# A change to a kernel

A Trainium2 kernel in raw Bass. Each change is traced through the code before it is run; then its result is given, and at the end why.

## The inputs

From the reference program:

~~~python
kernel_name = 'mk_decoder_preln_d1_seqx_r8_c8e0a4'
~~~

The reference program's inputs, by name, type and shape:

~~~text
x: float32 [32, 128, 128]
ctx_768: float32 [32, 128, 96]
L0_attn_Wh: float32 [128, 128]
L0_attn_bh: float32 [128]
L0_attn_Wq: float32 [128, 128]
L0_attn_bq: float32 [128]
L0_attn_Wk: float32 [128, 128]
L0_attn_bk: float32 [128]
L0_attn_Wv: float32 [128, 128]
L0_attn_bv: float32 [128]
L0_attn_beta: float32 [128]
L0_attn_ln_w: float32 [128]
L0_attn_ln_b: float32 [128]
L0_attn_Wo: float32 [128, 128]
L0_attn_bo: float32 [128]
L0_xattn_Wq: float32 [128, 1024]
L0_xattn_Wk: float32 [96, 1024]
L0_xattn_Wv: float32 [96, 1024]
L0_xattn_Wo: float32 [1024, 128]
L0_xattn_bo: float32 [128]
L0_ffn_gate_w: float32 [128, 8]
L0_ffn_sh_gate: float32 [128, 256]
L0_ffn_sh_up: float32 [128, 256]
L0_ffn_sh_down: float32 [256, 128]
L0_ffn_rt_gate: float32 [8, 128, 256]
L0_ffn_rt_up: float32 [8, 128, 256]
L0_ffn_rt_down: float32 [8, 256, 128]
~~~

## The kernel

This version passes the check below. Parts that the changes do not touch are left out, as marked.

~~~python
import itertools
from contextlib import ExitStack
import concourse.bass as bass
from concourse import mybir
F32 = mybir.dt.float32
F32R = mybir.dt.float32r
BF16 = mybir.dt.bfloat16
I32 = mybir.dt.int32
ALU = mybir.AluOpType
ACT = mybir.ActivationFunctionType
AX = mybir.AxisListType
P = 128
class Ring:
    def __init__(self, banks, ready, emptied):
        self.banks, self.ready, self.emptied = banks, ready, emptied
        self.order, self.engine, self.nth, self.index = [], [], [], {}
        self.claimed = 0
    def add(self, name, engine):
        self.index[name] = len(self.order)
        self.nth.append(self.engine.count(engine) + 1)
        self.order.append(name)
        self.engine.append(engine)
    def bank(self, name):
        return self.banks[self.index[name] % len(self.banks)]
    def made(self, name):
        return self.ready, self.index[name] + 1
    def freed(self, name):
        k = self.index[name]
        return self.emptied[self.engine[k]], self.nth[k]
    def tenant(self, name):
        k = self.index[name]
        assert k == self.claimed, (name, self.order[self.claimed])
        self.claimed += 1
        return self.order[k - len(self.banks)] if k >= len(self.banks) else None
# ... lines 35 to 37 left out
def decoder_layer(nc, x, ctx_in, Wh, bh, Wq, bq, Wk, bk, Wv, bv, beta, ln_w, ln_b, Wo, bo,
                  XWq, XWk, XWv, XWo, Xbo, gate_w, sh_gate, sh_up, sh_down, rt_gate, rt_up, rt_down,
                  r_scratch, routed, out):
    B, S, D = x.shape
    DE = ctx_in.shape[2]
    INNER = XWq.shape[1]
    DH = 64
    XH = INNER // DH
    AH = 16
    E, _, I = rt_gate.shape
    GB = 4
    NG = B // GB
    NC = 4
    NK = INNER // P
# ... lines 52 to 62 left out
    with ctx:
        def sb(name, shape, dt=F32):
            return ctx.enter_context(nc.sbuf_tensor(name, shape, dt))
        def sem(name):
            return ctx.enter_context(nc.semaphore(name))
# ... lines 68 to 70 left out
        wq_hi = sb("wq_hi", [P, D], F32R)
        wq_lo = sb("wq_lo", [P, D], F32R)
        wkvh_hi = sb("wkvh_hi", [P, 3 * D], F32R)
        wkvh_lo = sb("wkvh_lo", [P, 3 * D], F32R)
        wo = sb("wo", [P, D])
        bq_col = sb("bq_col", [P, 1])
# ... lines 77 to 90 left out
        ctx_nat = sb("ctx_nat", [P, GB, DE])
        ctxT_hi = sb("ctxT_hi", [DE, 2, GB * S], F32R)
        ctxT_lo = sb("ctxT_lo", [DE, 2, GB * S], F32R)
        xn2T_hi = sb("xn2T_hi", [P, 2, GB * S], F32R)
        xn2T_lo = sb("xn2T_lo", [P, 2, GB * S], F32R)
        x1b = sb("x1b", [P, 2, GB, D])
        xn = sb("xn", [P, GB, D])
        xnT_hi = sb("xnT_hi", [P, GB * S], F32R)
        xnT_lo = sb("xnT_lo", [P, GB * S], F32R)
        qsT = sb("qsT", [P, GB * S])
        kvm = sb("kvm", [P, GB, KVW])
        rden1 = sb("rden1", [P, GB, AH])
        x1 = sb("x1", [P, GB, D])
# ... lines 104 to 107 left out
        qT = sb("qT", [P, 2, NK, 2 * S])
# ... lines 109 to 113 left out
        mneg = sb("mneg", [P, 2, XH])
        den = sb("den", [P, 2, XH])
        rden = sb("rden", [P, 2, XH])
        gate = sb("gate", [P, E])
        sh_gu_hi = sb("sh_gu_hi", [P, 2 * I], F32R)
        sh_gu_lo = sb("sh_gu_lo", [P, 2 * I], F32R)
        sh_dn = sb("sh_dn", [P, I // P, D])
        before = sb("before", [P, P], BF16)
# ... lines 122 to 124 left out
        x2 = sb("x2", [P, 2, GB, D])
# ... lines 126 to 129 left out
        h3 = sb("h3", [P, GB, D])
        h3T = sb("h3T", [P, GB * S])
        h3T_hi = sb("h3T_hi", [P, GB * S], F32R)
        h3T_lo = sb("h3T_lo", [P, GB * S], F32R)
# ... lines 134 to 137 left out
        score = sb("score", [P, 2, GB])
        act3 = sb("act3", [P, I // P, GB * S])
        rank = sb("rank", [P, GB, E])
# ... lines 141 to 152 left out
        part = sb("part", [1, E, E])
        tiles_to = sb("tiles_to", [1, E])
        taken = sb("taken", [1, E + 1])
        first = sb("first", [1, E + 1])
# ... lines 157 to 165 left out
        xin, hkv, attn, hw, hb = [s1_work[:, a:b] for a, b in zip(ends, ends[1:])]
        xin = xin.rearrange("p (a b n) -> p a b n", a=2, b=GB)
        hkv, attn, hw, hb = [v.rearrange("p (b n) -> p b n", b=GB) for v in (hkv, attn, hw, hb)]
        rt_gu = s1_work[:, 0:E * 2 * I]
        x1n = xn
        gT = qsT
# ... lines 172 to 184 left out
        bank = [ctx.enter_context(nc.psum_tensor(f"bank{i}", [P, 512], F32)) for i in range(8)]
# ... lines 186 to 201 left out
        xT_hi = sem("xT_high_part")
        h3_hi = sem("ffn_input_high_part")
# ... lines 204 to 210 left out
        hi_in = [sem("ctxT_high_part"), sem("x1T_high_part")]
# ... lines 212 to 217 left out
        exp_done = sem("exp_done")
# ... lines 219 to 243 left out
        act_done = sem("activation_done")
# ... lines 245 to 262 stand in the diff
        POOL_S1 = {(0, 0): "rstd of x", (0, 1): "normalise x", (1, 1): "gate terms",
                   (1, 3): "rstd of attention", (2, 3): "rstd of x1", (3, 0): "normalise x1",
                   (3, 3): "residual"}
        PE_F = {(1, 3): "turn h", (2, 0): "logits", (2, 2): "rank", (2, 1): "gate and up 0",
                (5, 0): "gate and up 1", (5, 1): "down"}
        ACT_F = {(1, 3): "copy h^T", (2, 0): "score", (2, 1): "tanh 0", (5, 0): "tanh 1"}
        DVE_F = {(1, 1): "normalise", (1, 3): "h^T low", (2, 0): "route", (2, 2): "rows", (2, 1): "activate 0",
                 (5, 0): "activate 1", (5, 1): "shared"}
# ... lines 271 to 279 left out
        MOVED.update({
# ... lines 281 to 285 left out
                 (1, "project second pair"): (-1, 1), (1, "second pair"): (-1, 1)})
        def steps_at(table_, starts, n, b):
            return [(g, step) for g, a in enumerate(starts) for (slot, beat), step in table_.items()
# ... lines 289 to 309 stand in the diff
            early = [("k", pair, i) for pair, i in EARLY_K.get((n, b), ())]
            part = "k" if n % 2 else "q"
            pair = (n + 3) // 2 if n % 2 else (n + 2) // 2
            return early + [(part, pair, b)] * ((2 if part == "k" else 0) <= pair < B // 2)
        def v_of(n, b):
            if (n, b) == (-4, 1):
                return [(0, 0), (0, 1)]
            return [(n + 1, b // 2)] * (b % 2 and 0 < n + 1 < B)
        def qk_engine(part, pair, i):
# ... lines 319 to 325 stand in the diff
                for m, half in v_of(n, b):
# ... lines 327 to 358 stand in the diff
            def load_x(g):
# ... lines 360 to 382 left out
            sp.dma_start(gate[:], gate_w).then_inc(wm_in, 16)
            sp.dma_start(rawgu[:, 0:I], sh_gate).then_inc(wm_in, 16)
            sp.dma_start(rawgu[:, I:], sh_up).then_inc(wm_in, 16)
            sp.dma_start(sh_dn[:], sh_down.rearrange("(k p) n -> p k n", p=P)).then_inc(wm_in, 16)
# ... lines 387 to 398 stand in the diff
            sp.dma_start(gu_v[:, :, I:], rt_up.rearrange("e h i -> h e i")).then_inc(wr_in, 16)
            sp.wait_ge(s_ready, 4 * (B - 2))
# ... lines 401 to 422 left out
        def _(pool):
# ... lines 424 to 426 left out
            def normalise(dst, src, k, c, g):
                pool.wait_ge(rstd_in[k], g + 1)
                nc.gpsimd.tensor_tensor(dst, src, spread(mv[:, k, :, 0], 2, D), ALU.subtract).then_inc(centred[c], 1)
                pool.wait_ge(centred[c], g)
                nc.gpsimd.tensor_tensor(dst, dst, spread(rstd[:, k], 2, D), ALU.mult).then_inc(normed[k], 1)
            def s1(g, step):
# ... lines 433 to 444 stand in the diff
# ... lines 445 to 452 left out
            def ffn(g, step):
                if step == "rstd":
                    pool.wait_ge(x2_in, g + 1)
                    nc.gpsimd.tensor_tensor(rstd3[:], var3[:], neg_half[:], ALU.pow).then_inc(rstd3_in, 1)
                if step == "record":
                    if g >= 2:
                        pool.wait_ge(routed_in[g % 2], 16 * GB * (g // 2))
                    pool.wait_ge(score_in, g + 1)
                    nc.gpsimd.tensor_tensor(record[:, g % 2, :, 0:D], h3[:], spread(score[:, 1], 2, D), ALU.mult)\
                        .then_inc(rec_h, 1)
                    nc.gpsimd.iota(record[:, g % 2, :, 2 * D].bitcast(I32), [[S, GB]], base=GB * S * g,
                                   channel_multiplier=1).then_inc(rec_t, 1)
                if step.startswith("scatter"):
                    pool.wait_ge(rows_in, g + 1)
                    pool.wait_ge(rec_x, g + 1)
                    pool.wait_ge(rec_h, g + 1)
                    pool.wait_ge(rec_t, g + 1)
                    b = int(step[-1])
                    pool.indirect_dma_start(
                        routed, bass.IndirectOffsetOnAxis(ap=row_i[:, g % 2, b:b + 1], axis=0),
                        record[:, g % 2, b, :], None).then_inc(routed_in[g % 2], 16)
# ... lines 474 to 547 left out
        def _(dve):
# ... lines 549 to 567 left out
            def made(ring, name):
                dve.wait_ge(*ring.made(name))
                return ring.bank(name)
            def s1(g, step):
                if step == "stats of x":
                    dve.wait_ge(x_in[g % 2], 16 * (g // 2 + 1))
                    stats_of(0, xin[:, g % 2])
                    if g == 0:
# ... lines 576 to 578 left out
                        nc.vector.tensor_tensor(wkvh_lo[:], rawkvh, wkvh_hi[:].bitcast(F32), ALU.subtract)
# ... lines 580 to 606 stand in the diff
                        for j in range(2):
                            last = nc.vector.tensor_tensor(
# ... lines 609 to 616 stand in the diff
# ... lines 617 to 622 left out
                if step == "gating, second half":
                    dve.wait_ge(rstd_in[1], g + 1)
                    for b in range(GB):
                        last = nc.vector.scalar_tensor_tensor(out=attn[:, b, :], in0=attn[:, b, :],
                                                              scalar=rstd[:, 1, b:b + 1], in1=hb[:, b, :],
# ... lines 628 to 642 stand in the diff
                    stats_of(2, x1)
                    if g == 0:
# ... lines 645 to 660 stand in the diff
                        last = nc.vector.tensor_scalar(h3[:, b, :], x2[:, g % 2, b, :], mv3[:, g % 2, b, 0:1],
# ... lines 662 to 719 stand in the diff
                cols = slice(8 * j, 8 * j + 8)
                nc.vector.reciprocal(rden[:, m % 2, cols], den[:, m % 2, cols]).then_inc(rec_done, 1)
# ... lines 722 to 791 left out
            for n in range(FIRST, B):
                for b in range(NC):
                    if b == 0 and live(n):
                        reciprocal(n, 1)
                    if (n, b) == (B - 1, 0):
# ... lines 797 to 811 stand in the diff
                        dve.wait_ge(w_hi, 1)
                        nc.vector.tensor_tensor(xwk_lo[:], rawk, xwk_hi[:].bitcast(F32), ALU.subtract)\
# ... lines 814 to 827 left out
                    for g, step in steps_at(DVE_S1, S1_AT, n, b):
                        if g == 0 and step == "first pair":
                            dve.wait_ge(consts, CONSTS_BIAS)
                        if g == 0 and step == "mask":
# ... lines 832 to 843 stand in the diff
                if j >= 3:
                    dve.wait_ge(dn_ready, j - 2)
                nc.vector.scalar_tensor_tensor(out=act4[:, j % 3], in0=tanh4[:, j % 2], scalar=1.0, in1=ps[:, 0:I],
                                               op0=ALU.add, op1=ALU.mult).then_inc(act_half, 1)
# ... lines 848 to 857 left out
            for j in range(TILES + 3):
# ... lines 859 to 866 left out
                if j in TABLE_STEPS:
                    if j == TABLE_STEPS[0]:
                        dve.wait_ge(*r2.freed((NG - 1, "k")))
                    second_table(TABLE_STEPS.index(j))
        @block.scalar
        def _(act):
            def made(ring, name):
                act.wait_ge(*ring.made(name))
# ... lines 875 to 911 stand in the diff
                nc.scalar.copy(probT[:, m % 2, c * 512:(c + 1) * 512], made(r1, ("T", m, c))[:])\
                    .then_inc(r1.emptied["act"], 1)
            def empty_PV(m, j):
                nc.scalar.copy(oT[:, m % 2, j * 512:(j + 1) * 512], made(r1, ("PV", m, j))[:])\
                    .then_inc(r1.emptied["act"], 1)
# ... lines 917 to 936 left out
            nc.scalar.copy(wq_hi[:], rawq1).then_inc(w1_hi, 1)
            for n in range(FIRST, B):
                for b in range(NC):
                    if (n, b) == (-1, 2):
                        act.wait_ge(wm_in, 16 * 4)
# ... lines 942 to 947 stand in the diff
                        if m == 0:
                            empty_v(m, half)
                    for piece in qk_of(n, b):
# ... lines 951 to 957 stand in the diff
                        empty_PV(n - 1, 1)
                    for g, step in steps_at(ACT_S1, S1_AT, n, b):
# ... lines 960 to 1003 left out
        def _(pe):
            def claim(ring, name):
                tenant = ring.tenant(name)
                if tenant is not None:
                    pe.wait_ge(*ring.freed(tenant))
                return ring.bank(name)
            def product3(ps, w_hi_, w_lo_, t_hi, t_lo):
# ... lines 1011 to 1089 stand in the diff
                    for b in range(1, GB):
                        for c in range(b):
                            last = pe.matmul(ps[:, b * E:(b + 1) * E], ones16[:], onehot[:, c, :],
                                             start=False, stop=(b == GB - 1 and c == b - 1))
# ... lines 1094 to 1108 stand in the diff
                    pe.wait_ge(*r1.freed(("q", pair, 2)))
# ... lines 1110 to 1121 stand in the diff
            def turn_probs(m, c):
                ps = claim(r1, ("T", m, c))
                pe.wait_ge(norm_done, NC * m + c + 1)
# ... lines 1125 to 1139 left out
            def out_product(m):
# ... lines 1141 to 1147 left out
                last.then_inc(r1.ready, 1)
            def make_qk(part, pair, i):
                ps = claim(r1, (part, pair, i))
# ... lines 1151 to 1157 stand in the diff
                    w = slice((2 * i + c) * P, (2 * i + c + 1) * P)
# ... lines 1159 to 1165 left out
                last.then_inc(r1.ready, 1)
            def make_v(m, half):
                ps = claim(r1, ("v", m, half))
# ... lines 1169 to 1175 stand in the diff
            def stay_awake(count):
# ... lines 1177 to 1180 left out
            for n in range(FIRST, B):
                for b in range(NC):
                    if (n, b) == (-4, 2):
# ... lines 1184 to 1191 stand in the diff
                        make_qk(*piece)
# ... lines 1193 to 1198 stand in the diff
                    if b == 2 and live(n - 1):
# ... lines 1200 to 1207 left out
            def vacate(name):
                pe.wait_ge(*r1.freed(name))
# ... lines 1210 to 1217 left out
            for j in range(TILES + 3):
                if j == 1:
                    out_product(B - 1)
                if j < TILES:
# ... lines 1222 to 1224 left out
                    pe.transpose(bank[0][:, 0:P], rec[:, j % RING, 0:D], ident[:]).then_inc(ft_ready, 1)
# ... lines 1226 to 1235 stand in the diff
                        pe.wait_ge(act_done, j - 3)
# ... lines 1237 to 1243 left out
                    held[j] = expert_of(j)
# ... lines 1245 to 1250 stand in the diff
                        pe.wait_ge(y_done, j - 4)
# ... lines 1252 to 1284 left out
~~~

## The check

Each version is built for the chip and then run in the instruction-level simulator with its race detector on. The run must end, and the outputs must be finite and agree with the reference within bounds. A version can fail by a data race, a semaphore race, a deadlock, NaN or inf, wrong values, a read of memory that it has not written, or a refusal by the build. The simulator fills memory that was never written with NaN and refuses most reads of bytes that still belong to an earlier tile.

## Change 1, to the kernel above

~~~diff
--- before.py
+++ after.py
@@ -245,18 +245,18 @@
         w4_in = sem("tile_weights_copied")
         dn_ready = sem("down_ready")
         y_done = sem("y_done")
-        def score_bank(m, c):
-            return bank[(NC * m + c) % 3]
-        r1 = Ring(bank[3:6], sem("r1_made"), {"act": sem("r1_emptied_act"), "dve": sem("r1_emptied_dve")})
-        r2 = Ring(bank[6:8], sem("r2_made"), {"act": sem("r2_emptied_act"), "dve": sem("r2_emptied_dve")})
+        score_bank = bank[0:NC]
+        r1 = Ring(bank[NC:], sem("r1_made"), {"act": sem("r1_emptied_act"), "dve": sem("r1_emptied_dve"),
+                                             "s1_act": sem("s1_emptied_act"), "s1_dve": sem("s1_emptied_dve"),
+                                             "ffn": sem("ffn_emptied_dve")})
         FIRST, LAST = -7, B
         S1_AT = [FIRST] + [GB * g - 6 for g in range(1, NG)]
         F_AT = [GB * g + GB for g in range(NG - 1)]
         PE_S1 = {(0, 2): "turn x", (0, 3): "project first pair", (1, 0): "project second pair",
                  (1, 1): "project q", (1, 2): "k^T v", (1, 3): "q k^T v", (2, 2): "turn gated",
-                 (2, 0): "turn context", (2, 3): "output", (3, 2): "turn x1"}
+                 (2, 1): "turn context", (2, 3): "output", (3, 2): "turn x1"}
         ACT_S1 = {(0, 2): "copy x^T", (1, 1): "sigmoids", (2, 2): "copy gated^T",
-                  (2, 0): "context high", (3, 2): "x1^T high"}
+                  (2, 1): "context high", (3, 2): "x1^T high"}
         DVE_S1 = {(0, 0): "stats of x", (0, 2): "x^T low", (0, 3): "first pair", (1, 0): "second pair", (1, 2): "mask",
                   (1, 3): "attention", (2, 0): "gating, first half", (2, 1): "gating, second half",
                   (2, 1.5): "context low", (2, 3): "x1", (3, 2): "x1^T low"}
@@ -289,21 +289,21 @@
                     if MOVED.get((g, step), (a + slot, int(beat))) == (n, b)]
         PE_TAIL = {3: ["turn h"], 4: ["logits"], 5: ["gate and up 0"], 6: ["rank"], 7: ["gate and up 1"],
                    9: ["down"]}
-        ACT_TAIL = {3: ["copy h^T"], 4: ["score"], 5: ["tanh 0"], 7: ["tanh 1"]}
+        ACT_TAIL = {3: ["copy h^T"], 5: ["score", "tanh 0"], 7: ["tanh 1"]}
         DVE_TAIL = {2: ["normalise"], 3: ["h^T low"], 4: ["route"], 5: ["activate 0"], 6: ["rows"], 7: ["activate 1"],
                     9: ["shared"]}
         POOL_TAIL = {1: ["rstd"], 6: ["record"], 9: ["scatter 0"], 10: ["scatter 1"], 11: ["scatter 2"],
                      12: ["scatter 3"]}
         TABLE_STEPS = (7, 8, 10)
         END_STEPS = range(8, 8 + E)
-        S1_BANKS = {"turn x": [(0, "dve")], "project first pair": [(1, "dve"), (2, "dve")],
-                    "project second pair": [(3, "dve"), (4, "dve")], "project q": [(5, "act")],
-                    "k^T v": [(6, "dve"), (7, "dve")], "q k^T v": [(8, "dve"), (9, "dve")],
-                    "turn gated": [(10, "act")], "output": [(11, "dve")], "turn context": [(13, "dve")],
-                    "turn x1": [(12, "dve")]}
-        F_BANKS = {"turn h": [("h", "dve")], "logits": [("l", "dve")],
-                   "gate and up 0": [("g0", "dve"), ("u0", "dve")], "rank": [("k", "dve")],
-                   "gate and up 1": [("g1", "dve"), ("u1", "dve")], "down": [("d", "dve")]}
+        S1_BANKS = {"turn x": [(0, "s1_dve")], "project first pair": [(1, "s1_dve"), (2, "s1_dve")],
+                    "project second pair": [(3, "s1_dve"), (4, "s1_dve")], "project q": [(5, "s1_act")],
+                    "k^T v": [(6, "s1_dve"), (7, "s1_dve")], "q k^T v": [(8, "s1_dve"), (9, "s1_dve")],
+                    "turn gated": [(10, "s1_act")], "output": [(11, "s1_dve")], "turn context": [(13, "s1_dve")],
+                    "turn x1": [(12, "s1_dve")]}
+        F_BANKS = {"turn h": [("h", "ffn")], "logits": [("l", "ffn")],
+                   "gate and up 0": [("g0", "ffn"), ("u0", "ffn")], "rank": [("k", "ffn")],
+                   "gate and up 1": [("g1", "ffn"), ("u1", "ffn")], "down": [("d", "ffn")]}
         EARLY_K = {(-6, 3): ((0, 0),), (-5, 0): ((0, 1), (0, 2)), (-5, 1): ((0, 3), (1, 0), (1, 1)), (-5, 3): ((1, 2),),
                    (-4, 1): ((1, 3),)}
         def qk_of(n, b):
@@ -319,7 +319,7 @@
             return "act" if i % 2 or (part == "k" and pair < 2) else "dve"
         def live(m):
             return 0 <= m < B
-        for n in range(FIRST, LAST + 1):
+        for n in range(FIRST, LAST):
             for b in range(NC):
                 if live(n):
                     r1.add(("T", n, b), "act")
@@ -327,32 +327,38 @@
                     r1.add(("v", m, half), "dve" if m else "act")
                 for piece in qk_of(n, b):
                     r1.add(piece, qk_engine(*piece))
+                for g, step in steps_at(PE_F, F_AT, n, b):
+                    if step == "gate and up 1":
+                        for u, engine in F_BANKS[step]:
+                            r1.add((g, u), engine)
                 if b == 0 and live(n - 1):
                     r1.add(("PV", n - 1, 0), "act")
                     r1.add(("PV", n - 1, 1), "act")
                 if b == 2 and live(n - 1):
                     r1.add(("out", n - 1), "dve")
-                for g, step in steps_at(PE_F, F_AT, n, b):
-                    if step == "gate and up 1":
-                        for u, engine in F_BANKS[step]:
-                            r2.add((g, u), engine)
                 for g, step in steps_at(PE_S1, S1_AT, n, b):
                     for u, engine in S1_BANKS[step]:
-                        r2.add((g, u), engine)
+                        r1.add((g, u), engine)
                 for g, step in steps_at(PE_F, F_AT, n, b):
                     if step != "gate and up 1":
                         for u, engine in F_BANKS[step]:
-                            r2.add((g, u), engine)
+                            r1.add((g, u), engine)
+        r1.add(("PV", B - 1, 0), "act")
+        r1.add(("PV", B - 1, 1), "act")
+        r1.add(("out", B - 1), "dve")
+        r2 = Ring([r1.bank(("PV", B - 1, 0)), r1.bank(("PV", B - 1, 1))], sem("r2_made"), {"ffn": sem("r2_emptied_dve")})
         for step in itertools.chain.from_iterable(PE_TAIL.values()):
             for u, engine in F_BANKS[step]:
                 r2.add((NG - 1, u), engine)
+        def ffn_ring(g):
+            return r2 if g == NG - 1 else r1
         CONSTS_FIRST = 3
         CONSTS_BIAS = CONSTS_FIRST + 3
         CONSTS_S1 = CONSTS_BIAS + D // AH
         CONSTS = CONSTS_S1 + 14
         TABLE_1, TAILS, TABLE_2 = 15, 16, 27
-        gu_bank = [bank[2], r1.bank(("PV", B - 1, 0)), r1.bank(("PV", B - 1, 1))]
-        down_bank = [bank[1], r1.bank(("out", B - 1))]
+        gu_bank = score_bank[1:]
+        down_bank = [r1.bank(("T", B - 1, NC - 1)), r1.bank(("out", B - 1))]
         block = ctx.enter_context(nc.Block())
         @block.sync
         def _(sp):
@@ -387,12 +393,12 @@
             sp.wait_ge(consts, CONSTS)
             sp.dma_start(routed[E * REGION:E * REGION + P, :], blank[:]).then_inc(blank_in, 16)
             for g in range(1, NG):
-                sp.wait_ge(*r2.made((g - 1, 13)))
+                sp.wait_ge(*r1.made((g - 1, 13)))
                 load_ctx(g)
                 if g + 1 < NG:
                     sp.wait_ge(x1_in, g)
                     load_x(g + 1)
-            sp.wait_ge(*r2.made((NG - 1, 10)))
+            sp.wait_ge(*r1.made((NG - 1, 10)))
             sp.wait_ge(x1_in, NG)
             gu_v = rt_gu.rearrange("p (e c) -> p e c", e=E)
             sp.dma_start(gu_v[:, :, 0:I], rt_gate.rearrange("e h i -> h e i")).then_inc(wr_in, 16)
@@ -433,12 +439,12 @@
                 if step == "rstd of x":
                     rstd_of(0, g)
                 if step == "normalise x" and g > 0:
-                    pool.wait_ge(*r2.made((g - 1, 12)))
+                    pool.wait_ge(*r1.made((g - 1, 12)))
                     normalise(xn[:], xin[:, g % 2], 0, 0, g)
                 if step == "normalise x1" and g > 0:
                     normalise(x1n[:], x1[:], 2, 1, g)
                 if step == "gate terms":
-                    pool.wait_ge(*r2.freed((g, 4)))
+                    pool.wait_ge(*r1.freed((g, 4)))
                     nc.gpsimd.tensor_tensor(hw[:], hkv[:, :, 0:D], spread(lnw_bc[:], 1, GB), ALU.mult)
                     nc.gpsimd.tensor_tensor(hb[:], hkv[:, :, 0:D], spread(lnb_bc[:], 1, GB), ALU.mult)\
                         .then_inc(gate_in, 1)
@@ -580,27 +586,27 @@
                         nc.vector.tensor_tensor(wq_lo[:], rawq1, wq_hi[:].bitcast(F32), ALU.subtract)\
                             .then_inc(w1_lo, 1)
                 if step == "x^T low":
-                    ps = made(r2, (g, 0))
+                    ps = made(r1, (g, 0))
                     dve.wait_ge(xT_hi, g + 1)
                     nc.vector.tensor_tensor(xnT_lo[:], ps[:], xnT_hi[:].bitcast(F32), ALU.subtract)\
-                        .then_inc(r2.emptied["dve"], 1)
+                        .then_inc(r1.emptied["s1_dve"], 1)
                 if step in ("first pair", "second pair"):
                     for u in ((1, 2) if step == "first pair" else (3, 4)):
-                        ps = made(r2, (g, u))
+                        ps = made(r1, (g, u))
                         if u == 1 and g > 0:
                             dve.wait_ge(gate_in, g)
                         nc.vector.tensor_tensor(hkv[:, u - 1, 0:3 * D], ps[:, 0:3 * D], b_hkv[:], ALU.add)\
-                            .then_inc(r2.emptied["dve"], 1)
+                            .then_inc(r1.emptied["s1_dve"], 1)
                 if step == "mask":
                     for u in (6, 7):
-                        ps = made(r2, (g, u))
+                        ps = made(r1, (g, u))
                         for j in range(2):
                             last = nc.vector.tensor_tensor(kvm[:, 2 * (u - 6) + j, :],
                                                            ps[:, j * KVW:(j + 1) * KVW], head_mask[:], ALU.mult)
-                        last.then_inc(r2.emptied["dve"], 1)
+                        last.then_inc(r1.emptied["s1_dve"], 1)
                 if step == "attention":
                     for u in (8, 9):
-                        ps = made(r2, (g, u))
+                        ps = made(r1, (g, u))
                         v = ps[:, 0:2 * KVW].rearrange("p (b n) -> p b n", n=KVW)
                         b0 = 2 * (u - 8)
                         link(nc.vector.reciprocal(rden1[:, b0:b0 + 2, :], v[:, :, D:KVW]))
@@ -609,8 +615,8 @@
                                 attn[:, b0 + j, :].rearrange("p (m h) -> p m h", h=AH),
                                 v[:, j, 0:D].rearrange("p (m h) -> p m h", h=AH),
                                 spread(rden1[:, b0 + j, :], 1, D // AH), ALU.mult)
-                        last.then_inc(r2.emptied["dve"], 1)
-                    dve.wait_ge(*r2.freed((g, 9)))
+                        last.then_inc(r1.emptied["s1_dve"], 1)
+                    dve.wait_ge(*r1.freed((g, 9)))
                     stats_of(1, attn)
                 if step == "gating, first half":
                     dve.wait_ge(stat_in[1], g + 1)
@@ -628,15 +634,15 @@
                                                               op0=ALU.mult, op1=ALU.add)
                     last.then_inc(normed[1], 1)
                 if step == "x1":
-                    ps = made(r2, (g, 11))
+                    ps = made(r1, (g, 11))
                     if g == 0:
                         dve.wait_ge(wl_in, 16 * 4)
                     else:
                         dve.wait_ge(x1b_in, g)
                     t = ps[:].rearrange("p (b n) -> p b n", n=D)
                     nc.vector.tensor_tensor(x1[:], t, spread(bo_bc[:], 1, GB), ALU.add)\
-                        .then_inc(r2.emptied["dve"], 1)
-                    dve.wait_ge(*r2.freed((g, 11)))
+                        .then_inc(r1.emptied["s1_dve"], 1)
+                    dve.wait_ge(*r1.freed((g, 11)))
                     nc.vector.scalar_tensor_tensor(out=x1[:], in0=x1[:], scalar=0.0, in1=xin[:, g % 2],
                                                    op0=ALU.max, op1=ALU.add).then_inc(x1_in, 1)
                     dve.wait_ge(x1_in, g + 1)
@@ -645,16 +651,17 @@
                         s1(1, "stats of x")
                         normalise_first(x1n, x1, 2)
                 if step == "context low":
-                    ps = made(r2, (g, 13))
+                    ps = made(r1, (g, 13))
                     dve.wait_ge(hi_in[0], g + 1)
                     nc.vector.tensor_tensor(ctxT_lo[:, g % 2], ps[0:DE, :], ctxT_hi[:, g % 2].bitcast(F32),
-                                            ALU.subtract).then_inc(r2.emptied["dve"], 1)
+                                            ALU.subtract).then_inc(r1.emptied["s1_dve"], 1)
                 if step == "x1^T low":
-                    ps = made(r2, (g, 12))
+                    ps = made(r1, (g, 12))
                     dve.wait_ge(hi_in[1], g + 1)
                     nc.vector.tensor_tensor(xn2T_lo[:, g % 2], ps[:], xn2T_hi[:, g % 2].bitcast(F32),
-                                            ALU.subtract).then_inc(r2.emptied["dve"], 1)
+                                            ALU.subtract).then_inc(r1.emptied["s1_dve"], 1)
             def ffn(g, step):
+                ring = ffn_ring(g)
                 if step == "normalise":
                     dve.wait_ge(rstd3_in, g + 1)
                     for b in range(GB):
@@ -662,58 +669,58 @@
                                                        rstd3[:, b:b + 1], ALU.subtract, ALU.mult)
                     last.then_inc(h3_in, 1)
                 if step == "h^T low":
-                    ps = made(r2, (g, "h"))
+                    ps = made(ring, (g, "h"))
                     dve.wait_ge(h3_hi, g + 1)
                     nc.vector.tensor_tensor(h3T_lo[:], ps[:], h3T_hi[:].bitcast(F32), ALU.subtract)\
-                        .then_inc(r2.emptied["dve"], 1)
+                        .then_inc(ring.emptied["ffn"], 1)
                 if step == "route":
-                    ps = made(r2, (g, "l"))
+                    ps = made(ring, (g, "l"))
                     lg = ps[:, 0:GB * E].rearrange("p (b e) -> p b e", e=E)
                     nc.vector.tensor_reduce(top[:], lg, AX.X, ALU.max).then_inc(top_in, 1)
                     dve.wait_ge(top_in, g + 1)
                     nc.vector.tensor_tensor(found[:], lg, spread(top[:], 2, E), ALU.is_equal)\
-                        .then_inc(r2.emptied["dve"], 1)
-                    dve.wait_ge(*r2.freed((g, "l")))
+                        .then_inc(ring.emptied["ffn"], 1)
+                    dve.wait_ge(*ring.freed((g, "l")))
                     link(nc.vector.tensor_tensor(found[:], found[:], expert_m[:], ALU.mult))
                     link(nc.vector.tensor_reduce(pick[:], found[:], AX.X, ALU.min))
                     nc.vector.tensor_tensor(onehot[:], expert_m[:], spread(pick[:], 2, E), ALU.is_equal)\
                         .then_inc(oh_in, 1)
                 if step in ("activate 0", "activate 1"):
                     k = int(step[-1])
-                    gps = r2.bank((g, f"g{k}"))
+                    gps = ring.bank((g, f"g{k}"))
                     dve.wait_ge(tanh_in, 2 * g + k + 1)
                     nc.vector.scalar_tensor_tensor(out=act3[:, k, :], in0=act3[:, k, :], scalar=1.0, in1=gps[:],
-                                                   op0=ALU.add, op1=ALU.mult).then_inc(r2.emptied["dve"], 1)
-                    ups = made(r2, (g, f"u{k}"))
-                    dve.wait_ge(*r2.freed((g, f"g{k}")))
+                                                   op0=ALU.add, op1=ALU.mult).then_inc(ring.emptied["ffn"], 1)
+                    ups = made(ring, (g, f"u{k}"))
+                    dve.wait_ge(*ring.freed((g, f"g{k}")))
                     nc.vector.scalar_tensor_tensor(out=act3[:, k, :], in0=act3[:, k, :], scalar=0.5, in1=ups[:],
-                                                   op0=ALU.mult, op1=ALU.mult).then_inc(r2.emptied["dve"], 1)
+                                                   op0=ALU.mult, op1=ALU.mult).then_inc(ring.emptied["ffn"], 1)
                 if step == "rows":
                     dve.wait_ge(score_t, g + 1)
                     nc.vector.tensor_scalar(score[:, 1, :], score[:, 0, :], 0.5, 0.5, ALU.mult, ALU.add)\
                         .then_inc(score_in, 1)
-                    ps = made(r2, (g, "k"))
+                    ps = made(ring, (g, "k"))
                     link(nc.vector.tensor_tensor(rank[:], ps[:, 0:GB * E].rearrange("p (b e) -> p b e", e=E),
                                                  spread(next_row[:], 1, GB), ALU.add))
                     nc.vector.tensor_tensor(next_row[:], ps[:, GB * E:GB * E + E], next_row[:], ALU.add)\
-                        .then_inc(r2.emptied["dve"], 1)
+                        .then_inc(ring.emptied["ffn"], 1)
                     link(nc.vector.tensor_tensor(rank[:], rank[:], onehot[:], ALU.mult))
                     link(nc.vector.tensor_reduce(row_f[:], rank[:], AX.X, ALU.add))
                     if g >= 2:
                         dve.wait_ge(routed_in[g % 2], 16 * GB * (g // 2))
                     nc.vector.tensor_copy(row_i[:, g % 2, :], row_f[:]).then_inc(rows_in, 1)
                 if step == "shared":
-                    ps = made(r2, (g, "d"))
+                    ps = made(ring, (g, "d"))
                     if g >= 2:
                         dve.wait_ge(routed_in[g % 2], 16 * GB * (g // 2))
                     nc.vector.tensor_tensor(record[:, g % 2, :, D:2 * D], ps[:].rearrange("p (b n) -> p b n", n=D),
-                                            x2[:, g % 2], ALU.add).then_inc(r2.emptied["dve"], 1)
-                    dve.wait_ge(*r2.freed((g, "d")))
+                                            x2[:, g % 2], ALU.add).then_inc(ring.emptied["ffn"], 1)
+                    dve.wait_ge(*ring.freed((g, "d")))
                     dve.sem_inc(rec_x, 1)
             def row_max(m, c):
                 dve.wait_ge(s_ready, NC * m + c + 1)
                 nc.vector.tensor_reduce(mneg[:, m % 2, c * NC:(c + 1) * NC],
-                                        score_bank(m, c)[:].rearrange("p (h k) -> p h k", k=S), AX.X, ALU.max,
+                                        score_bank[c][:].rearrange("p (h k) -> p h k", k=S), AX.X, ALU.max,
                                         negate=True).then_inc(max_done, 1)
             def reciprocal(m, j):
                 dve.wait_ge(exp_done, NC * m + 2 * j + 2)
@@ -797,15 +804,21 @@
                         fill_first_table()
                     if b == 2 and live(n + 1):
                         reciprocal(n + 1, 0)
-                    if b % 2 == 0 and live(n + 1):
-                        row_max(n + 1, b)
-                        row_max(n + 1, b + 1)
+                    if b == 2 and live(n + 1):
+                        row_max(n + 1, 2)
+                        row_max(n + 1, 3)
                     for m, half in v_of(n, b):
                         if m > 0:
                             empty_v(m, half)
                     for piece in qk_of(n, b):
                         if qk_engine(*piece) == "dve":
                             empty_qk(*piece)
+                    for g, step in steps_at(DVE_F, F_AT, n, b):
+                        if step == "activate 1":
+                            ffn(g, step)
+                    if b == 0 and live(n + 1):
+                        row_max(n + 1, 0)
+                        row_max(n + 1, 1)
                     if b == 2 and live(n - 1):
                         residual(n - 1)
                     if (n, b) == (FIRST + 1, 1):
@@ -832,12 +845,13 @@
                             dve.wait_ge(consts, CONSTS_S1)
                         s1(g, step)
                     if (n, b) == (B - 2, 0):
-                        dve.wait_ge(*r2.freed((NG - 2, "k")))
+                        dve.wait_ge(*r1.freed((NG - 2, "k")))
                         first_table()
                     for g, step in steps_at(DVE_F, F_AT, n, b):
                         if g == 0 and step == "route":
                             dve.wait_ge(consts, CONSTS)
-                        ffn(g, step)
+                        if step != "activate 1":
+                            ffn(g, step)
             def activate(j):
                 dve.wait_ge(gu_tanh, j + 1)
                 ps = gu_bank[j % 3]
@@ -875,37 +889,38 @@
                 return ring.bank(name)
             def s1(g, step):
                 if step == "copy x^T":
-                    nc.scalar.copy(xnT_hi[:], made(r2, (g, 0))[:]).then_inc(xT_hi, 1)
+                    nc.scalar.copy(xnT_hi[:], made(r1, (g, 0))[:]).then_inc(xT_hi, 1)
                 if step == "sigmoids":
-                    act.wait_ge(*r2.freed((g, 4)))
+                    act.wait_ge(*r1.freed((g, 4)))
                     nc.scalar.activation(hkv[:, :, D:2 * D], hkv[:, :, D:2 * D], ACT.Sigmoid).then_inc(k_sig, 1)
-                    ps = made(r2, (g, 5))
+                    ps = made(r1, (g, 5))
                     if g == 0:
                         act.wait_ge(bq_in, 16)
-                    nc.scalar.activation(qsT[:], ps[:], ACT.Sigmoid, bias=bq_col[:]).then_inc(r2.emptied["act"], 1)
+                    nc.scalar.activation(qsT[:], ps[:], ACT.Sigmoid, bias=bq_col[:]).then_inc(r1.emptied["s1_act"], 1)
                 if step == "copy gated^T":
-                    nc.scalar.copy(gT[:], made(r2, (g, 10))[:]).then_inc(r2.emptied["act"], 1)
+                    nc.scalar.copy(gT[:], made(r1, (g, 10))[:]).then_inc(r1.emptied["s1_act"], 1)
                 if step == "context high":
-                    nc.scalar.copy(ctxT_hi[:, g % 2], made(r2, (g, 13))[0:DE, :]).then_inc(hi_in[0], 1)
+                    nc.scalar.copy(ctxT_hi[:, g % 2], made(r1, (g, 13))[0:DE, :]).then_inc(hi_in[0], 1)
                 if step == "x1^T high":
-                    nc.scalar.copy(xn2T_hi[:, g % 2], made(r2, (g, 12))[:]).then_inc(hi_in[1], 1)
+                    nc.scalar.copy(xn2T_hi[:, g % 2], made(r1, (g, 12))[:]).then_inc(hi_in[1], 1)
             def ffn(g, step):
+                ring = ffn_ring(g)
                 if step == "copy h^T":
-                    nc.scalar.copy(h3T_hi[:], made(r2, (g, "h"))[:])
-                    nc.scalar.copy(h3T[:], r2.bank((g, "h"))[:]).then_inc(h3_hi, 1)
+                    nc.scalar.copy(h3T_hi[:], made(ring, (g, "h"))[:])
+                    nc.scalar.copy(h3T[:], ring.bank((g, "h"))[:]).then_inc(h3_hi, 1)
                 if step == "score":
                     act.wait_ge(top_in, g + 1)
                     nc.scalar.activation(score[:, 0, :], top[:], ACT.Tanh, scale=0.5).then_inc(score_t, 1)
                 if step in ("tanh 0", "tanh 1"):
                     k = int(step[-1])
-                    ps = made(r2, (g, f"g{k}"))
+                    ps = made(ring, (g, f"g{k}"))
                     nc.scalar.activation(act3[:, k, :], ps[:], ACT.Tanh, scale=0.5).then_inc(tanh_in, 1)
             def exp_chunk(m, c):
                 act.wait_ge(max_done, NC * m + c + 1)
                 for i in range(NC):
                     p = c * NC + i
                     last = nc.scalar.activation(prob[:, m % 2, p * S:(p + 1) * S],
-                                                score_bank(m, c)[:, i * S:(i + 1) * S], ACT.Exp, bias=mneg[:, m % 2, p:p + 1],
+                                                score_bank[c][:, i * S:(i + 1) * S], ACT.Exp, bias=mneg[:, m % 2, p:p + 1],
                                                 accum_out=den[:, m % 2, p:p + 1])
                 last.then_inc(exp_done, 1)
             def empty_T(m, c):
@@ -942,6 +957,9 @@
                         nc.scalar.copy(sh_gu_hi[:], rawgu).then_inc(wm_hi, 1)
                     if live(n):
                         empty_T(n, b)
+                    for g, step in steps_at(ACT_F, F_AT, n, b):
+                        if step == "tanh 1" and b == 0:
+                            ffn(g, step)
                     if live(n + 1):
                         exp_chunk(n + 1, b)
                     for m, half in v_of(n, b):
@@ -951,7 +969,7 @@
                         if qk_engine(*piece) == "act":
                             empty_qk(*piece)
                     for g, step in steps_at(ACT_F, F_AT, n, b):
-                        if step == "tanh 1":
+                        if step == "tanh 1" and b > 0:
                             ffn(g, step)
                     if b == 0 and live(n - 1):
                         empty_PV(n - 1, 0)
@@ -1011,79 +1029,81 @@
                 pe.matmul(ps, w_hi_, t_hi, start=True, stop=False)
                 pe.matmul(ps, w_hi_, t_lo, start=False, stop=False)
                 return pe.matmul(ps, w_lo_, t_hi, start=False, stop=True)
-            def turned(g, u, src, wide=D):
-                ps = claim(r2, (g, u))
+            def turned(ring, g, u, src, wide=D):
+                ps = claim(ring, (g, u))
                 for b in range(GB):
                     last = pe.transpose(ps[0:wide, b * S:(b + 1) * S], src[:, b, 0:wide], ident[:])
-                last.then_inc(r2.ready, 1)
+                last.then_inc(ring.ready, 1)
             def s1(g, step):
                 if step == "turn x":
                     pe.wait_ge(normed[0], g + 1)
-                    turned(g, 0, xn)
+                    turned(r1, g, 0, xn)
                 if step in ("project first pair", "project second pair"):
-                    pe.wait_ge(*r2.freed((g, 0)))
+                    pe.wait_ge(*r1.freed((g, 0)))
                     for u in ((1, 2) if step == "project first pair" else (3, 4)):
-                        ps = claim(r2, (g, u))
+                        ps = claim(r1, (g, u))
                         product3(ps[:, 0:3 * D], xnT_hi[:, (u - 1) * S:u * S], xnT_lo[:, (u - 1) * S:u * S], wkvh_hi[:],
-                                 wkvh_lo[:]).then_inc(r2.ready, 1)
+                                 wkvh_lo[:]).then_inc(r1.ready, 1)
                 if step == "project q":
-                    product3(claim(r2, (g, 5))[:], wq_hi[:], wq_lo[:], xnT_hi[:], xnT_lo[:]).then_inc(r2.ready, 1)
+                    product3(claim(r1, (g, 5))[:], wq_hi[:], wq_lo[:], xnT_hi[:], xnT_lo[:]).then_inc(r1.ready, 1)
                 if step == "k^T v":
                     pe.wait_ge(k_sig, g + 1)
                     for u in (6, 7):
-                        ps = claim(r2, (g, u))
+                        ps = claim(r1, (g, u))
                         for j in range(2):
                             b = 2 * (u - 6) + j
                             last = pe.matmul(ps[:, j * KVW:(j + 1) * KVW], hkv[:, b, D:2 * D], hkv[:, b, 2 * D:],
                                              start=True, stop=True)
-                        last.then_inc(r2.ready, 1)
+                        last.then_inc(r1.ready, 1)
                 if step == "q k^T v":
+                    pe.wait_ge(*r1.freed((g, 5)))
                     for u in (8, 9):
-                        ps = claim(r2, (g, u))
-                        pe.wait_ge(*r2.freed((g, u - 2)))
+                        ps = claim(r1, (g, u))
+                        pe.wait_ge(*r1.freed((g, u - 2)))
                         for j in range(2):
                             b = 2 * (u - 8) + j
                             last = pe.matmul(ps[:, j * KVW:(j + 1) * KVW], qsT[:, b * S:(b + 1) * S], kvm[:, b, :],
                                              start=True, stop=True)
-                        last.then_inc(r2.ready, 1)
+                        last.then_inc(r1.ready, 1)
                 if step == "turn gated":
                     pe.wait_ge(normed[1], g + 1)
-                    turned(g, 10, attn)
+                    turned(r1, g, 10, attn)
                 if step == "output":
-                    ps = claim(r2, (g, 11))
-                    pe.wait_ge(*r2.freed((g, 10)))
+                    ps = claim(r1, (g, 11))
+                    pe.wait_ge(*r1.freed((g, 10)))
                     if g == 0:
                         pe.wait_ge(wo_in, 16)
                     for b in range(GB):
                         last = pe.matmul(ps[:, b * D:(b + 1) * D], gT[:, b * S:(b + 1) * S], wo[:],
                                          start=True, stop=True)
-                    last.then_inc(r2.ready, 1)
+                    last.then_inc(r1.ready, 1)
                 if step == "turn context":
                     pe.wait_ge(c_in, 16 * (g + 1))
-                    turned(g, 13, ctx_nat, DE)
+                    turned(r1, g, 13, ctx_nat, DE)
                 if step == "turn x1":
                     pe.wait_ge(normed[2], g + 1)
-                    turned(g, 12, x1n)
+                    turned(r1, g, 12, x1n)
             def ffn(g, step):
+                ring = ffn_ring(g)
                 if step == "turn h":
                     pe.wait_ge(h3_in, g + 1)
-                    turned(g, "h", h3)
+                    turned(ring, g, "h", h3)
                 if step == "logits":
-                    ps = claim(r2, (g, "l"))
-                    pe.wait_ge(*r2.freed((g, "h")))
+                    ps = claim(ring, (g, "l"))
+                    pe.wait_ge(*ring.freed((g, "h")))
                     if g == 0:
                         pe.wait_ge(wm_lo, 1)
                     for b in range(GB):
                         last = pe.matmul(ps[:, b * E:(b + 1) * E], h3T[:, b * S:(b + 1) * S], gate[:],
                                          start=True, stop=True)
-                    last.then_inc(r2.ready, 1)
+                    last.then_inc(ring.ready, 1)
                 if step in ("gate and up 0", "gate and up 1"):
                     k = int(step[-1])
                     for name, c0 in ((f"g{k}", k * P), (f"u{k}", I + k * P)):
-                        product3(claim(r2, (g, name))[:], sh_gu_hi[:, c0:c0 + P], sh_gu_lo[:, c0:c0 + P], h3T_hi[:],
-                                 h3T_lo[:]).then_inc(r2.ready, 1)
+                        product3(claim(ring, (g, name))[:], sh_gu_hi[:, c0:c0 + P], sh_gu_lo[:, c0:c0 + P], h3T_hi[:],
+                                 h3T_lo[:]).then_inc(ring.ready, 1)
                 if step == "rank":
-                    ps = claim(r2, (g, "k"))
+                    ps = claim(ring, (g, "k"))
                     pe.wait_ge(oh_in, g + 1)
                     pe.matmul(ps[:, 0:GB * E], before[:], onehot[:].rearrange("p b e -> p (b e)"),
                               start=True, stop=False)
@@ -1094,15 +1114,15 @@
                     for b in range(GB):
                         last = pe.matmul(ps[:, GB * E:GB * E + E], ones16[:], onehot[:, b, :],
                                          start=(b == 0), stop=(b == GB - 1))
-                    last.then_inc(r2.ready, 1)
+                    last.then_inc(ring.ready, 1)
                 if step == "down":
-                    ps = claim(r2, (g, "d"))
-                    pe.wait_ge(*r2.freed((g, "u1")))
+                    ps = claim(ring, (g, "d"))
+                    pe.wait_ge(*ring.freed((g, "u1")))
                     for b in range(GB):
                         for k in range(I // P):
                             last = pe.matmul(ps[:, b * D:(b + 1) * D], act3[:, k, b * S:(b + 1) * S], sh_dn[:, k, :],
                                              start=(k == 0), stop=(k == I // P - 1))
-                    last.then_inc(r2.ready, 1)
+                    last.then_inc(ring.ready, 1)
             def scores(m, j):
                 pair, cols = m // 2, slice((m % 2) * S, (m % 2) * S + S)
                 if j == 0 and m % 2 == 0:
@@ -1110,12 +1130,12 @@
                     pe.wait_ge(*r1.freed(("q", pair, 3)))
                     if m == 0:
                         pe.wait_ge(*r1.freed(("k", pair, 3)))
-                if 2 * m + j > 0:
-                    pe.wait_ge(exp_done, NC * m + 2 * j - 1)
+                if m > 0:
+                    pe.wait_ge(exp_done, NC * (m - 1) + 2 * j + 2)
                 for i in range(4):
                     for half in range(2):
                         rows = slice(DH * half, DH * half + DH)
-                        last = pe.matmul(score_bank(m, 2 * j + half)[:, i * S:(i + 1) * S], qT[rows, pair % 2, 4 * j + i, cols],
+                        last = pe.matmul(score_bank[2 * j + half][:, i * S:(i + 1) * S], qT[rows, pair % 2, 4 * j + i, cols],
                                          kT[rows, pair % 2, 4 * j + i, cols], start=True, stop=True)
                         if i == 3:
                             last.then_inc(s_ready, 1)
@@ -1151,7 +1171,7 @@
                 g = pair // 2
                 cols = slice((pair % 2) * 2 * S, (pair % 2) * 2 * S + 2 * S)
                 if i == 0:
-                    pe.wait_ge(*r2.freed((g, 12 if part == "q" else 13)))
+                    pe.wait_ge(*r1.freed((g, 12 if part == "q" else 13)))
                     if pair == 0:
                         pe.wait_ge(w_lo, 1 if part == "k" else 2)
                 for c in range(2):
@@ -1169,7 +1189,7 @@
                 g, b = m // GB, m % GB
                 keys, cols = slice(b * S, (b + 1) * S), slice(half * 512, (half + 1) * 512)
                 if m == 0:
-                    pe.wait_ge(*r2.freed((g, 13)))
+                    pe.wait_ge(*r1.freed((g, 13)))
                     pe.wait_ge(w_lo, 3)
                 product3(ps[:], ctxT_hi[:, g % 2, keys], ctxT_lo[:, g % 2, keys], xwv_hi[:, cols], xwv_lo[:, cols])\
                     .then_inc(r1.ready, 1)
@@ -1184,8 +1204,6 @@
                         stay_awake(8)
                     if live(n):
                         turn_probs(n, b)
-                    if b % 2 == 0 and live(n + 1):
-                        scores(n + 1, b // 2)
                     for m, half in v_of(n, b):
                         make_v(m, half)
                     for piece in qk_of(n, b):
@@ -1193,6 +1211,9 @@
                     for g, step in steps_at(PE_F, F_AT, n, b):
                         if step == "gate and up 1":
                             ffn(g, step)
+                    if b == 0 and live(n + 1):
+                        scores(n + 1, 0)
+                        scores(n + 1, 1)
                     if b == 0 and live(n - 1):
                         prob_v(n - 1, 0)
                         prob_v(n - 1, 1)
@@ -1226,10 +1247,6 @@
                 if 0 <= j - 1 < TILES:
                     if j == 1:
                         pe.wait_ge(exp_done, NC * B)
-                    if j == 2:
-                        vacate(("PV", B - 1, 0))
-                    if j == 3:
-                        vacate(("PV", B - 1, 1))
                     pe.wait_ge(ft_copied, j)
                     pe.wait_ge(w4_in, j)
                     if j > 3:
@@ -1245,6 +1262,8 @@
                 if 0 <= j - 3 < TILES:
                     e = held.pop(j - 3)
                     pe.wait_ge(act_done, j - 2)
+                    if j == 3:
+                        vacate(("T", B - 1, NC - 1))
                     if j == 4:
                         vacate(("out", B - 1))
                     if j > 4:
~~~

### Trace

**Step 1. The hunks in order.**
- Banks: `score_bank(m, c)` over three rotating banks becomes `score_bank = bank[0:NC]`, fixed banks 0 to 3. `r1` becomes banks 4 to 7 with five emptied semaphores.
- Tables: "turn context" and "context high" move from (2, 0) to (2, 1). ACT tail "score" moves from 4 to 5. Tags become `s1_dve`, `s1_act` and `ffn`.
- Ring build: all main-loop entries go in `r1`, with PV and out of B-1 appended. `r2` becomes two banks, those of PV(B-1, 0) and PV(B-1, 1), holding only group NG-1.
- `gu_bank` becomes banks 1 to 3, and `down_bank` the banks of T(B-1, 3) and out(B-1).
- SP and Pool: waits renamed to `r1`.
- DVE: increments renamed; `ffn` selects its ring; "activate 1" and `row_max` move.
- ACT: renames; "tanh 1" runs before the exp at b == 0.
- PE: renames; a new wait on freed (g, 5); both score halves at b == 0 with a new exp threshold. In the tail two PV vacates go and a T vacate is added.

**Step 2. Ring order against PE order.** `tenant` asserts that claims follow `order`. The build adds T, v, qk, gate and up 1, PV (b == 0), out (b == 2), S1, remaining F. PE runs `turn_probs`, `make_v`, `make_qk`, "gate and up 1", scores (claims nothing), `prob_v`, then the b == 2 work; the lines after that are left out, and the old build put S1 before F too. After the loop come PV0, PV1, out, as appended. `r1.ready` is raised by PE alone, and the Trainium skill's tensor engine page states that MATMULs complete in program order, so index + 1 is a sound count.

**Step 3. Does each emptied counter rise in ring order?** `nth` counts within a tag.
- `s1_dve`, ring, by the tables without `MOVED`: 0, 1, 2, 3, 4, 6, 7, 8, 9, 13, 11, 12. DVE: x^T low, both pairs, mask, attention, context low (2, 1.5), x1, x1^T low. Equal.
- `s1_act`: 5, then 10, as in "sigmoids" and "copy gated^T".
- `ffn`, by the tables without `MOVED`: h, l, g0, u0, k, g1, u1, d. DVE: (1,3), (2,0), (2,1), (2,2), (5,0), (5,1). Equal; by the tables group g+1's h falls at (4g+9, 3), after d of g at (4g+9, 1).
- `dve`: v, q or k, out; DVE runs `empty_v`, `empty_qk`, `residual`. `act`: T, v(0), q or k, PV, in that order on ACT.

Each tag has one incrementing engine, so no counter mixes sources.

**Step 4. The g = 0 context.** `EARLY_K` makes k(0, 0) at (-6, 3), which waits for freed (0, 13), while the default place is now (-5, 1). The old default (-5, 0) was also too late, so the passing code must have moved it in `MOVED`, whose lines are left out. For g = 1 the turn is at n = 0, b = 1; k pair 2 starts at n = 1. The order holds.

**Step 5. Scores and their banks.** For m > 0 PE waits for `NC * (m - 1) + 2 * j + 2`. With m = 1, j = 0 this is 2: chunks 0 and 1 of m = 0 are read from banks 0 and 1. With j = 1 it is 4, covering banks 2 and 3. Each exp follows its `row_max` through `max_done`, so DVE's read is ordered too.

Are q and k there when both halves run at b = 0? m = 2p runs at n = 2p-1; q pair p is made at n = 2p-2 and k at 2p-3, or earlier by `EARLY_K` for pairs 0 and 1. The visible waits on q 2 and q 3 cover DVE and ACT, and the k pieces come earlier on those queues.

Reuse of `mneg` and `prob`: scores(n+1) comes after exp of n and after T(n, 0) on PE, so exp(n+1) cannot overtake readers of n-1.

**Step 6. Can the shared ring deadlock at b = 0?** Take n = 4g+9. For g <= 4, PE entries are T, k, g1, u1, PV0, PV1. u1's tenant is the entry before T: output 11 of the earlier beat if S1 is still running, freed by DVE "x1" at (n-1, 3).

ACT runs empty_T, tanh 1, then exp(n+1, 0). DVE runs empty_qk, activate 1, then row_max(n+1, 0). Exp needs row_max, which needs scores, made after u1. Tanh 1 stands ahead of exp on ACT and activate 1 ahead of row_max on DVE, so neither waits on the other in a circle. PV0 takes T's bank (ACT); PV1 takes k's (DVE).

At b = 2, reciprocal(n+1, 0) needs exp chunks 0 and 1, from ACT beats 0 and 1, whose maxima came in DVE beat 0. Rows 2 and 3 are already scored, so ACT's exp chunk 2 is satisfied. A "tanh 1" moved to b > 0 goes after exp, and DVE's row_max at b = 2 precedes activate 1, so that order closes as well.

**Step 7. Data dependencies that the two-bank ring used to imply.**
- `qsT` before q k^T v: with four banks, claiming 8 no longer implies 5 freed. The added `pe.wait_ge(*r1.freed((g, 5)))` closes it.
- kvm: `freed((g, u - 2))`. gT: `freed((g, 10))`. hkv: `k_sig`, which waits for freed (g, 4). xnT: freed (g, 0).
- h3T and its halves: logits waits for freed h, and DVE's subtraction waits `h3_hi`. act3: down waits for freed u1.
- Overwrites of hkv, kvm, qsT, xnT and act3 by the next group wait on a later PE product; PE order puts the old reads first.

**Step 8. Tail banks.** `turn h` at j = 3 claims `r2` with tenant None. Is PV(B-1, 0) emptied by then? `out_product(B - 1)` at j == 1 needs `oT`, which ACT's PV copies write; its waits are left out, but that data dependency predates the change. PE is in order from there.

Bank 0 takes the record transpose at j = 0. PE has waited for norm_done through T(B-1, 3), and normalising follows exp, so bank 0 is drained. Banks 1 to 3 start after `exp_done, NC * B`, so dropping the PV vacates leaves nothing unprotected there.

Down: j == 3 vacates T, j == 4 vacates out. If nothing lies between T(B-1, 3) and PV0, the four last entries cover four distinct banks, disjoint from `r2`. A step moved to (B-1, 3) would break that; `MOVED` does not show it.

**Step 9. Tail ACT order.** Score then tanh 0 at 5: of ACT's work DVE "activate 0" at 5 waits only for tanh 0, and "rows" at 6 for `score_t`. `route` at 4 raises `top_in` first. No cycle.

**Step 10. SP's `s_ready >= 4 * (B - 2)`.** It is now met at (B-4, 0) instead of (B-4, 2). The DMAs behind it are left out. Last k work is at B-5; q and v of B-4 continued past the old point as well, so only work at b = 0 to 1 of that beat, and T(B-4, 2), loses cover.

**Step 11. Weighing.** Orders, counters and waits agree. The riskiest new access is PE's read of `qsT` in q k^T v, closed by freed (g, 5); next is `r2` over the PV banks, resting on `out_product`. The residue is in unseen lines: `MOVED`, and the loads behind `s_ready`. The forecast is a pass.

Verdict before the run: it passes the check (chance of passing: 77 in 100).

### Result

The version passed the check. It also gave the right result on a Trainium2 chip.

## Why change 1 passed

A near version failed with a data race:

~~~text
RaceCondition: Single-core race (core 0)
READ(qsT) without proper synchronization with prior op WRITE(qsT) which is Activation instruction #38, but this READ is only synchronized with Activation instructions through #37.
Prior Instruction I-3988 : ACT Activation wait:S[r1_made]>=34 out=[dt.float32@qsT_set:[[512, 128], [1, 512]]] in=[dt.float32@bank5_set:[[512, 128], [1, 512]], dt.float32@bq_col_set:[[1, 128], [1, 1]], 1, 0] func=ActivationFunctionType.Sigmoid  update:S[s1_emptied_act]++1
[cut]
~~~

From that version to this one:

~~~diff
--- before.py
+++ after.py
@@ -1057,4 +1057,5 @@
                         last.then_inc(r1.ready, 1)
                 if step == "q k^T v":
+                    pe.wait_ge(*r1.freed((g, 5)))
                     for u in (8, 9):
                         ps = claim(r1, (g, u))
~~~

The easiest place to break is PE's read of `qsT` in "q k^T v". The passing kernel ran these units in a two-bank ring: claiming unit 7 evicted unit 5 and so waited until ACT's sigmoid into `qsT` had finished. Change 1 gives `r1` four banks, and that cover goes. The line `pe.wait_ge(*r1.freed((g, 5)))` restores it, since the sigmoid itself increments `r1.emptied["s1_act"]`.

The near version lacks only that line. Its message names the write: ACT `Sigmoid` into `qsT`, `wait:S[r1_made]>=34`, bank5. Counting the printed ring: 14 entries of group 0, 8 early k, 2 v, 4 q, then units 0 to 4 of group 1 make 33, so unit 5 of group 1 has index 33, value 34 and bank 4 + 33 % 4 = 5. Units 5, 6, 7, 8 follow with nothing between, so claim of 8 evicts unit 4 and claim of 9 evicts 5. The reader is likely unit 8's matmul. Its cover "through #37" is likely the `k_sig` sigmoid, issued just before #38.

The rule comes from the code and the message: a ring claim waits only for its evicted tenant to be freed, so a data dependency that neither that free nor another wait covers needs its own wait.

The trace in hindsight. The forecast was right. Step 7 decided it: it named the lost order between unit 5 and the `qsT` read, and the added wait that closes it; the near version's race confirms exactly that. One sentence of step 8 is false as worded: of the last four entries only T(B-1, 3) and out(B-1), the two down banks, are disjoint from `r2`, whose banks are those of PV0 and PV1. The conclusion drawn from it stands.

Steps 2, 4, 8 and 10 rested partly on left-out lines: the PE order after the b == 2 work, the contents of `MOVED`, the waits inside `out_product`, and the loads behind `s_ready`. Step 6 also takes `n = 4g+9`, which for the last in-loop group is B+1, past the loop, so `MOVED` must place it. The pass in the simulator, and the right result on the chip, leave no fault showing in the version as run; they do not show which unseen line closes each doubt.

To carry over. When units move from a two-bank ring to a larger shared one, list every data dependency that a bank claim used to imply, such as `qsT` through unit 5, and check that each now has a wait that covers it, counting tenants for a later group as well as the first.
